# A change to a kernel

A Trainium2 kernel in raw Bass. Each change is traced through the code before it is run; then its result is given, and at the end why.

## The inputs

From the reference program:

~~~python
kernel_name = 'mk_gnn_resnorm_d1_gnn_r16_0762b3'
~~~

The reference program's inputs, by name, type and shape:

~~~text
x: float32 [512, 768]
src: int32 [16896]
dst: int32 [16896]
L0_gnn_W1: float32 [768, 6144]
L0_gnn_a_src1: float32 [8, 768]
L0_gnn_a_dst1: float32 [8, 768]
L0_gnn_b1: float32 [6144]
L0_gnn_W2: float32 [6144, 768]
L0_gnn_a_src2: float32 [1, 768]
L0_gnn_a_dst2: float32 [1, 768]
L0_gnn_b2: float32 [768]
~~~

## The kernel

This version passes the check below. Lines that stand in the diff are not repeated here, as marked.

~~~python
import concourse.bass as bass
from concourse import mybir
from contextlib import ExitStack
def gat_resnorm_kernel(nc, x, xT, src, dst, W1, as1, ad1, b1c, W2, as2, ad2, b2, out):
    f32, f32r, bf16 = mybir.dt.float32, mybir.dt.float32r, mybir.dt.bfloat16
    i32, f16 = mybir.dt.int32, mybir.dt.float16
    ALU, ACT = mybir.AluOpType, mybir.ActivationFunctionType
    N, D, H, E = 512, 768, 8, 16896
    NT, FT = N // 128, D // 128
    HALF = D // 2
    EJ = E // 128
    GROUPS = [27, 27, 26, 26, 26]
# ... lines 13 to 19 stand in the diff
    with ctx:
        def sem(name):
            s = ctx.enter_context(nc.semaphore(name))
            count[name] = 0
            return (name, s)
        def put(eng, waits, fn, done=None, by=1):
            for w in waits:
                if w is None:
                    continue
                (name, s), v = w
                if seen.get((eng, name), 0) < v:
                    seen[eng, name] = v
                    queue[eng].append(lambda e, s=s, v=v: e.wait_ge(s, v))
            if done is None:
                queue[eng].append(lambda e: fn())
                return None
            count[done[0]] += by
            queue[eng].append(lambda e: fn().then_inc(done[1], by))
            return (done, count[done[0]])
        def sb(name, shape, dt, where=ctx):
            return where.enter_context(nc.sbuf_tensor(name, shape, dt))
        V, A, G, T, S = nc.vector, nc.scalar, nc.gpsimd, nc.tensor, nc.sync
        xTh = sb("xTh", [128, FT, N], f32r)
        xTl = sb("xTl", [128, FT, N], f32r)
        CT = sb("CT", [128, NT, N], f32)
        Mk = sb("Mk", [128, NT, N], bf16)
        Wr = sb("Wr", [128, NR, D], f32)
        W2h = sb("W2h", [128, N2, D], f32r)
        W2l = sb("W2l", [128, N2, D], f32r)
        h32 = sb("h32", [128, 2, D], f32)
        hh = sb("hh", [128, NT, D], f32r)
        hl = sb("hl", [128, NT, D], f32r)
        abc = sb("abc", [128, 2, 2, D], f32)
        rb = sb("rb", [128, N], f32)
        idn = sb("idn", [128, 128], f32)
        oner = sb("oner", [128, 128], f32r)
        b1s = sb("b1s", [128, H * FT], f32)
        asd = sb("asd", [128, 2, 2, NT], f32)
        amx = sb("amx", [128, NT], f32)
        zm = sb("zm", [128, NT], f32)
        mc = sb("mc", [128, NT], f32)
        junk = sb("junk", [128, D], bf16)
        with ExitStack() as c1:
            W1h = sb("W1h", [128, FT, D], f32r, c1)
            W1l = sb("W1l", [128, FT, D], f32r, c1)
        c2 = ctx.enter_context(ExitStack())
        xr = sb("xr", [128, NT, D], f32, c2)
        res = sb("res", [128, NT, D], f32, c2)
        b2b = sb("b2b", [128, D], f32, c2)
        a2b = sb("a2b", [128, 2, D], f32, c2)
        st6 = sb("st6", [128, NT, 2, 6], f32, c2)
        mv = sb("mv", [128, NT, 2], f32, c2)
        rs = sb("rs", [128, NT, 2], f32, c2)
# ... lines 73 to 79 stand in the diff
            t2 = sb("t2", [128, EJ], i32, c3)
            t3 = sb("t3", [128, EJ], i32, c3)
# ... lines 82 to 87 stand in the diff
            ohs = sb("ohs", [128, OHR, 256], bf16, c3)
            ji = sb("ji", [128, 2, 2, N], i32, c3)
            jf = sb("jf", [128, 2, 2, N], i32, c3)
            cnt = sb("cnt", [128, 2, 2, N], i32, c3)
# ... lines 92 to 101 stand in the diff
            return [(O[t][:, 0:512], 0, 512), (O[4 + t // 2][:, 256 * (t % 2):256 * (t % 2) + 256], 512, 768)]
        ring = {"k": 0, "rel": [None, None]}
        def bank():
# ... lines 105 to 141 stand in the diff
        def split_w2(h, k):
            n, m = load_raw(W2[D * h + 128 * k:D * h + 128 * k + 128, :])
            q = w2["n"] % N2
            w2["n"] += 1
            mh = put("act", [m, w2["free"][q]], lambda: A.copy(W2h[:, q, :], Wr[:, n, :]), s_w2h)
            ml = put("pool", [m, mh, w2["free"][q]],
                     lambda: G.tensor_tensor(W2l[:, q, :], Wr[:, n, :], W2h[:, q, :].bitcast(f32), ALU.subtract), s_w2l)
            raw["free"][n] = ml
            w2_m[h, k] = (q, [mh, ml])
        abc_m, as_done = {}, {}
        def load_abc(h):
            abc_m[h] = [
                put("sp", [as_done.get(h - 2)],
                    lambda a=a, i=i: S.dma_start(abc[:, h % 2, i, :], a[h:h + 1, :].broadcast_to([128, D])),
                    s_abc[2 * (h % 2) + i], 16)
                for i, a in enumerate((as1, ad1))]
        m_io = put("pool", [], lambda: G.iota(ioi[:, :], pattern=[[1, N]], base=0, channel_multiplier=0), s_io)
        m_oner = put("pool", [], lambda: G.memset(oner[:, :].bitcast(f32), 1.0), s_cst)
        m_z = put("pool", [], lambda: G.memset(idn[:, :], 0.0), s_cst)
        m_idn = put("pool", [m_z], lambda: G.affine_select(
            out=idn[:, :], in_=idn[:, :], compare_op=ALU.not_equal, fill=1.0, base=0,
            pattern=[[-1, 128]], channel_multiplier=1), s_cst)
        m_iof = put("dve", [m_io], lambda: V.tensor_copy(iof[:, :], ioi[:, :]), s_iof)
        m_df = put("dve", [m_dst], lambda: V.tensor_copy(df[:, :], di[:, :]), s_key)
        put("dve", [m_src], lambda: V.tensor_scalar(t1[:, :], si[:, :], 127, None, ALU.bitwise_and), s_key)
        m_t2 = put("dve", [], lambda: V.tensor_scalar(t2[:, :], si[:, :], 1, 128, ALU.logical_shift_right, ALU.bitwise_and), s_key)
# ... lines 168 to 177 stand in the diff
        for k in range(FT):
# ... lines 179 to 185 stand in the diff
                m_ji[g] = put("act", [m_grp[g], m_jf.get(g - 2)],
                              lambda b=b: A.copy(ji[:, g % 2, b, :], O[2 * (g % 2) + b][:, :]), s_ji)
            to = cnt if g == 0 else jf
            m_jf[g] = None
            put("dve", [m_ji[g], m_cnt.get(g - 1)], lambda: V.tensor_scalar(
# ... lines 191 to 246 stand in the diff
                mk = put("pe", [rel, m, m_idn], lambda t=t: T.transpose(
                    bk[:, 128 * t:128 * t + 128], col[:, t:t + 1].broadcast_to([128, 128]), idn[:, :]),
                    s_bc if t == NT - 1 else None)
            return k, bk, mk
        def scores_1(h):
            par = h % 2
# ... lines 253 to 266 stand in the diff
                out=mc[:, :], in0=zm[:, :], scalar=SLOPE, in1=zm[:, :], op0=ALU.mult, op1=ALU.max), s_mc)
            for t in range(NT):
                mL[t] = put("dve", [mL[t]], lambda t=t: V.scalar_tensor_tensor(
                    out=L[:, t, :], in0=L[:, t, :], scalar=SLOPE, in1=L[:, t, :], op0=ALU.mult, op1=ALU.max), s_lk)
            P_m[h] = (mL, mm)
        def scores_2(h):
            mL, mm = P_m[h]
            km, bm, m_m = bcast(mc, mm)
            exps = []
            for t in range(NT):
                ms = put("dve", [mL[t], m_m], lambda t=t: V.tensor_tensor(L[:, t, :], L[:, t, :], bm[:, :], ALU.subtract), s_sub)
                exps.append(put("act", [ms], lambda t=t: A.activation(L[:, t, :], L[:, t, :], ACT.Exp), s_exp))
            ring["rel"][km] = ms
            P_m[h] = []
            for t in range(NT):
                mp = put("dve", [exps[t]], lambda t=t: V.scalar_tensor_tensor(
                    out=L[:, t, :], in0=L[:, t, :], scalar=1.0, in1=CT[:, t, :], op0=ALU.min, op1=ALU.mult), s_P)
                mh = put("act", [mp, A_done.get(h - 1)], lambda t=t: A.copy(Ph[:, t, :], L[:, t, :]), s_Ph)
# ... lines 285 to 297 stand in the diff
        y_m = {}
        def stage_A(h, c):
            k, bk, rel = bank()
            for t in range(NT):
                passes = ((hh, Ph, [hh_m[h, t], P_m[h][t][0]]), (hh, Pl, [P_m[h][t][1]]), (hl, Ph, [hl_m[h, t]]))
                for p, (ha, pa, ws) in enumerate(passes):
                    m = put("pe", [rel, *ws], lambda ha=ha, pa=pa, t=t, p=p: T.matmul(
                        bk[:, :], ha[:, t, 128 * c:128 * c + 128], pa[:, t, :],
# ... lines 306 to 418 stand in the diff
        outv = out.rearrange("(t p) f -> p t f", p=128)
        mr_m = {}
# ... lines 421 to 430 stand in the diff
            for i, (ob, lo, hi) in enumerate(pieces):
                mr = put("dve", [m, m_dn, m_xb, hl_m[H, d]], lambda d=d, ob=ob, lo=lo, hi=hi: V.scalar_tensor_tensor(
                    out=res[:, d, lo:hi], in0=ob, scalar=dn[:, d, 0:1], in1=xr[:, d, lo:hi], op0=ALU.mult, op1=ALU.add), s_res)
            mr_m[d] = mr
            for i in range(2):
# ... lines 436 to 442 stand in the diff
            last = put("sp", [mf], lambda d=d: S.dma_start(outv[:, d, :], res[:, d, :]), s_out, 16)
        queue["sp"].append(lambda e: e.wait_ge(last[0][1], last[1]))
        with nc.Block() as block:
            def run(name):
                def body(e):
                    for step in queue[name]:
                        step(e)
                return body
            block.sync(run("sp"))
            block.scalar(run("act"))
            block.vector(run("dve"))
            block.gpsimd(run("pool"))
            block.tensor(run("pe"))
def kernel(**inputs):
    import numpy as np
    import concourse.bacc as bacc
    from concourse import mybir as mb
    from concourse.bass_utils import run_bass_kernel_spmd
    nc = bacc.Bacc("TRN2", target_bir_lowering=False, num_devices=1)
    p = "L0_gnn_"
    x = np.asarray(inputs["x"])
    b1 = np.asarray(inputs[p + "b1"])
    given = [("x", x), ("xT", x.T), ("src", inputs["src"]), ("dst", inputs["dst"]), ("W1", inputs[p + "W1"]),
             ("as1", inputs[p + "a_src1"]), ("ad1", inputs[p + "a_dst1"]), ("b1c", b1.reshape(48, 128).T),
             ("W2", inputs[p + "W2"]), ("as2", inputs[p + "a_src2"]), ("ad2", inputs[p + "a_dst2"]),
             ("b2", inputs[p + "b2"])]
    arrays, args = {}, []
    for name, a in given:
        a = np.ascontiguousarray(np.asarray(a))
        arrays[f"in_{name}"] = a
        args.append(nc.dram_tensor(f"in_{name}", a.shape, mb.dt.from_np(a.dtype), kind="ExternalInput").ap())
    o = nc.dram_tensor("out_0", (512, 768), mb.dt.float32, kind="ExternalOutput").ap()
    gat_resnorm_kernel(nc, *args, o)
    r = run_bass_kernel_spmd(nc, [arrays], core_ids=[0])
    return r.results[0]["out_0"]
~~~

## The check

Each version is built for the chip and then run in the instruction-level simulator with its race detector on. The run must end, and the outputs must be finite and agree with the reference within bounds. A version can fail by a data race, a semaphore race, a deadlock, NaN or inf, wrong values, a read of memory that it has not written, or a refusal by the build. The simulator fills memory that was never written with NaN and refuses most reads of bytes that still belong to an earlier tile.

## Change 1, to the kernel above

~~~diff
--- before.py
+++ after.py
@@ -13,7 +13,7 @@
     OHR = 8
     FIELD = 4096
     SLOPE, EPS, LN_EPS, BIG = 0.2, 1e-16, 1e-5, 1e30
-    NR, N2 = 5, 3
+    NR, N2, NY, LASTC = 5, 4, 3, 3
     queue = {"sp": [], "act": [], "dve": [], "pool": [], "pe": []}
     count, seen = {}, {}
     ctx = ExitStack()
@@ -73,7 +73,6 @@
         dn = sb("dn", [128, NT, 2], f32, c2)
         sb("pad", [128, 9216 - (2 * NT * D + 3 * D + NT * 12 + 3 * NT * 2)], f32, c2)
         with ExitStack() as c3:
-            xTr = sb("xTr", [128, FT, N], f32, c3)
             si = sb("si", [128, EJ], i32, c3)
             di = sb("di", [128, EJ], i32, c3)
             t1 = sb("t1", [128, EJ], i32, c3)
@@ -82,6 +81,9 @@
             df = sb("df", [128, EJ], f32, c3)
             uf = sb("uf", [128, EJ], f32, c3)
             wf = sb("wf", [128, EJ], f32, c3)
+            nuf = sb("nuf", [128, EJ], f32, c3)
+            nwf = sb("nwf", [128, EJ], f32, c3)
+            dist = sb("dist", [128, 2, 256], f16, c3)
             ioi = sb("ioi", [128, N], i32, c3)
             iof = sb("iof", [128, N], f16, c3)
             ohd = sb("ohd", [128, OHR, N], bf16, c3)
@@ -92,10 +94,11 @@
         L = sb("L", [128, NT, N], f32)
         Ph = sb("Ph", [128, NT, N], f32r)
         Pl = sb("Pl", [128, NT, N], f32r)
-        y = sb("y", [128, 2, N], f32)
-        ex = sb("ex", [128, 2, N], f32)
+        y2 = sb("y2", [128, N], f32)
         gh = sb("gh", [128, FT, N], f32r)
         gl = sb("gl", [128, FT, N], f32r)
+        ys = [L[:, 0, :], L[:, 1, :], y2[:, :]]
+        exs = [L[:, 2, :], L[:, 3, :]]
         O = [ctx.enter_context(nc.psum_tensor(f"O{i}", [128, 512], f32)) for i in range(6)]
         R = [ctx.enter_context(nc.psum_tensor(f"R{i}", [128, 512], f32)) for i in range(2)]
         def Ocols(t):
@@ -105,37 +108,37 @@
             k = ring["k"] % 2
             ring["k"] += 1
             return k, R[k], ring["rel"][k]
-        s_edge, s_xT, s_b1, s_out = sem("s_edge"), sem("s_xT"), sem("s_b1"), sem("s_out")
+        s_edge, s_b1, s_out = sem("s_edge"), sem("s_b1"), sem("s_out")
         s_edg2 = sem("s_edg2")
         s_wr = [sem(f"s_wr{i}") for i in range(NR)]
         s_abc = [sem(f"s_abc{i}") for i in range(4)]
         s_xr, s_b2, s_a2 = sem("s_xr"), sem("s_b2"), [sem("s_a20"), sem("s_a21")]
         s_io, s_cst, s_iof, s_key = sem("s_io"), sem("s_cst"), sem("s_iof"), sem("s_key")
-        s_oh, s_hist, s_ji, s_jf, s_cnt, s_CT = (sem(n) for n in ("s_oh", "s_hist", "s_ji", "s_jf", "s_cnt", "s_CT"))
+        s_ds, s_os, s_oh, s_hist, s_ji, s_jf, s_cnt, s_CT = (sem(n) for n in ("s_ds", "s_os", "s_oh", "s_hist", "s_ji", "s_jf", "s_cnt", "s_CT"))
         s_CTt, s_mk = sem("s_CTt"), sem("s_mk")
-        s_xh, s_xl, s_w1h, s_w1l, s_w2h, s_w2l = (sem(n) for n in ("s_xh", "s_xl", "s_w1h", "s_w1l", "s_w2h", "s_w2l"))
+        s_w1d, s_xh, s_xl, s_w1h, s_w1l, s_w2h, s_w2l = (sem(n) for n in ("s_w1d", "s_xh", "s_xl", "s_w1h", "s_w1l", "s_w2h", "s_w2l"))
         s_B, s_h32, s_hh, s_hl, s_asd = (sem(n) for n in ("s_B", "s_h32", "s_hh", "s_hl", "s_asd"))
-        s_lk, s_bc, s_amx, s_zm, s_mc, s_L, s_sub, s_exp = (sem(n) for n in ("s_lk", "s_bc", "s_amx", "s_zm", "s_mc", "s_L", "s_sub", "s_exp"))
+        s_sm, s_lk, s_bc, s_amx, s_zm, s_mc, s_L, s_sub, s_exp = (sem(n) for n in ("s_sm", "s_lk", "s_bc", "s_amx", "s_zm", "s_mc", "s_L", "s_sub", "s_exp"))
         s_P, s_Ph, s_Pl, s_den, s_rb0, s_rb = (sem(n) for n in ("s_P", "s_Ph", "s_Pl", "s_den", "s_rb0", "s_rb"))
         s_A, s_y, s_ex, s_em, s_g, s_gh, s_gl, s_C = (sem(n) for n in ("s_A", "s_y", "s_ex", "s_em", "s_g", "s_gh", "s_gl", "s_C"))
         s_xb, s_D, s_dn, s_res, s_st, s_mv, s_rs, s_fin = (sem(n) for n in ("s_xb", "s_D", "s_dn", "s_res", "s_st", "s_mv", "s_rs", "s_fin"))
         m_src = put("sp", [], lambda: S.dma_start(si[:, :], src.rearrange("(p j) -> p j", p=128)), s_edge, 16)
         m_dst = put("sp", [], lambda: S.dma_start(di[:, :], dst.rearrange("(p j) -> p j", p=128)), s_edg2, 16)
-        m_xT = put("sp", [], lambda: S.dma_start(xTr[:, :, :], xT.rearrange("(t p) n -> p t n", p=128)), s_xT, 16)
         m_b1 = put("sp", [], lambda: S.dma_start(b1s[:, :], b1c), s_b1, 16)
         raw = {"n": 0, "free": [None] * NR}
-        def load_raw(rows):
+        def load_raw(rows, width=D):
             n = raw["n"] % NR
             raw["n"] += 1
-            m = put("sp", [raw["free"][n]], lambda: S.dma_start(Wr[:, n, :], rows), s_wr[n], 16)
+            m = put("sp", [raw["free"][n]], lambda: S.dma_start(Wr[:, n, 0:width], rows), s_wr[n], 16)
             return n, m
         w1_m, w2_m = {}, {}
         B_done, C_done, A_done = {}, {}, {}
-        def split_w1(h, k):
+        def split_w1(h, k, low="pool"):
             n, m = load_raw(W1[128 * k:128 * k + 128, D * h:D * h + D])
             mh = put("act", [m, B_done.get(h - 1)], lambda: A.copy(W1h[:, k, :], Wr[:, n, :]), s_w1h)
-            ml = put("pool", [m, mh, B_done.get(h - 1)],
-                     lambda: G.tensor_tensor(W1l[:, k, :], Wr[:, n, :], W1h[:, k, :].bitcast(f32), ALU.subtract), s_w1l)
+            eng = G if low == "pool" else V
+            ml = put(low, [m, mh, B_done.get(h - 1)],
+                     lambda: eng.tensor_tensor(W1l[:, k, :], Wr[:, n, :], W1h[:, k, :].bitcast(f32), ALU.subtract), s_w1l if low == "pool" else s_w1d)
             raw["free"][n] = ml
             w1_m[h, k] = [mh, ml]
         w2 = {"n": 0, "free": [None] * N2}
@@ -168,10 +171,13 @@
         m_t3 = put("dve", [], lambda: V.tensor_scalar(t3[:, :], si[:, :], 7, 1, ALU.logical_shift_right, ALU.bitwise_and), s_key)
         put("dve", [m_t2], lambda: V.tensor_tensor(uf[:, :], t1[:, :], t2[:, :], ALU.add), s_key)
         m_key = put("dve", [m_t3], lambda: V.tensor_scalar(wf[:, :], t3[:, :], float(FIELD - 1), 1.0, ALU.mult, ALU.add), s_key)
+        m_nu = put("dve", [m_key], lambda: V.tensor_scalar(nuf[:, :], uf[:, :], -1.0, None, ALU.mult), s_key)
+        m_nw = put("dve", [m_key], lambda: V.tensor_scalar(nwf[:, :], wf[:, :], -1.0, None, ALU.mult), s_key)
         def split_x(k):
-            mh = put("act", [m_xT], lambda: A.copy(xTh[:, k, :], xTr[:, k, :]), s_xh)
-            ml = put("pool", [mh, m_xT], lambda: G.tensor_tensor(
-                xTl[:, k, :], xTr[:, k, :], xTh[:, k, :].bitcast(f32), ALU.subtract), s_xl)
+            n, m = load_raw(xT[128 * k:128 * k + 128, :], N)
+            mh = put("act", [m], lambda: A.copy(xTh[:, k, :], Wr[:, n, 0:N]), s_xh)
+            ml = raw["free"][n] = put("pool", [mh, m], lambda: G.tensor_tensor(
+                xTl[:, k, :], Wr[:, n, 0:N], xTh[:, k, :].bitcast(f32), ALU.subtract), s_xl)
             return mh, ml
         load_abc(0)
         x_m = []
@@ -179,7 +185,7 @@
             x_m.append(split_x(k))
             split_w1(0, k)
         hist = {}
-        j = 0
+        j, m_act = 0, [None, None]
         m_ji, m_jf, m_cnt, m_grp = {}, {}, {}, {}
         def decode(g):
             for b in range(2):
@@ -191,56 +197,63 @@
                 to[:, 0, :, :], ji[:, g % 2, :, :], FIELD - 1, None, ALU.bitwise_and), s_jf)
             m_jf[g] = put("dve", [], lambda: V.tensor_scalar(
                 to[:, 1, :, :], ji[:, g % 2, :, :], 12, None, ALU.logical_shift_right), s_jf)
-            if g:
+            if 0 < g < len(GROUPS) - 1:
                 m_cnt[g] = put("pool", [m_jf[g], m_jf[0], m_cnt.get(g - 1)], lambda: G.tensor_tensor(
                     cnt[:, :, :, :], cnt[:, :, :, :], jf[:, :, :, :], ALU.add), s_cnt)
         for g, size in enumerate(GROUPS):
             for b in range(size):
                 r = j % OHR
-                put("dve", [m_iof, m_df, hist.get(j - OHR)], lambda r=r, j=j: V.tensor_scalar(
+                m_oh = put("dve", [m_iof, m_df, hist.get(j - OHR)], lambda r=r, j=j: V.tensor_scalar(
                     ohd[:, r, :], iof[:, :], df[:, j:j + 1], None, ALU.is_equal), s_oh)
-                m_oh = put("dve", [m_key], lambda r=r, j=j: V.tensor_scalar(
-                    ohs[:, r, :], iof[:, 0:256], uf[:, j:j + 1], wf[:, j:j + 1], ALU.is_equal, ALU.mult), s_oh)
+                if j % 3 == 2:
+                    z = (j // 3) % 2
+                    m_ds = put("act", [m_iof, m_nw, m_act[z]], lambda z=z, j=j: A.activation(
+                        dist[:, z, :], iof[:, 0:256], ACT.Abs, bias=nuf[:, j:j + 1], scale=1.0), s_ds)
+                    m_os = m_act[z] = put("act", [m_ds, hist.get(j - OHR)], lambda z=z, r=r, j=j: A.activation(
+                        ohs[:, r, :], dist[:, z, :], ACT.Relu, bias=wf[:, j:j + 1], scale=nwf[:, j:j + 1]), s_os)
+                else:
+                    m_os = put("dve", [m_key], lambda r=r, j=j: V.tensor_scalar(
+                        ohs[:, r, :], iof[:, 0:256], uf[:, j:j + 1], wf[:, j:j + 1], ALU.is_equal, ALU.mult), s_oh)
                 for q in range(2):
-                    hist[j] = put("pe", [m_oh, m_ji.get(g - 2)], lambda r=r, q=q, g=g, b=b, size=size: T.matmul(
+                    hist[j] = put("pe", [m_oh, m_os, m_ji.get(g - 2)], lambda r=r, q=q, g=g, b=b, size=size: T.matmul(
                         O[2 * (g % 2) + q][:, :], ohs[:, r, 128 * q:128 * q + 128], ohd[:, r, :],
                         start=(b == 0), stop=(b == size - 1)), s_hist)
                 j += 1
                 if b == 8 and g:
                     decode(g - 1)
             m_grp[g] = hist[j - 1]
+        sm_m, L_free = {}, [None, None]
         hl_m, hh_m, h32_free, asd_m, P_m, rb_m = {}, {}, [None, None], {}, {}, {}
-        pl_m, gh_m, gl_m, y_free, ex_free = {}, {}, {}, [None, None], [None, None]
-        def split_h(h, t, slot, get, a_ap, m_a):
-            mhh = put("act", slot + [A_done.get(h - 1)], lambda: A.copy(hh[:, t, :], get), s_hh)
-            par = h % 2
+        pl_m, gh_m, gl_m, y_free, ex_free = {}, {}, {}, [None] * NY, [None, None]
+        def sums_h(h, t, ready, get, a_ap, m_a):
             for i in range(2):
-                m = put("dve", slot + [m_a[i], A_done.get(h - 1) if i == 0 else as_done.get("junk")], lambda i=i: V.tensor_tensor_reduce(
-                    out=(hl[:, t, :], junk[:, :])[i], in0=get, in1=a_ap[:, i, :], op0=ALU.mult, op1=ALU.add, scale=1.0, scalar=0.0,
-                    accum_out=asd[:, par, i, t:t + 1]), s_asd)
-            asd_m[h] = m
-            as_done[h] = as_done["junk"] = m
-            mhl = put("dve", [mhh, m, A_done.get(h - 1)], lambda: V.tensor_tensor(
+                m = put("dve", [ready, m_a[i], as_done.get("junk")], lambda i=i: V.tensor_tensor_reduce(
+                    out=junk[:, :], in0=get, in1=a_ap[:, i, :], op0=ALU.mult, op1=ALU.add, scale=1.0, scalar=0.0,
+                    accum_out=asd[:, h % 2, i, t:t + 1]), s_asd)
+                as_done["junk"] = m
+            asd_m[h] = as_done[h] = m
+        def split_h(h, t, ready, get):
+            hh_m[h, t] = put("act", [ready, A_done.get(h - 1)], lambda: A.copy(hh[:, t, :], get), s_hh)
+            hl_m[h, t] = put("dve", [hh_m[h, t], A_done.get(h - 1)], lambda: V.tensor_tensor(
                 hl[:, t, :], get, hh[:, t, :].bitcast(f32), ALU.subtract), s_hl)
-            hh_m[h, t], hl_m[h, t] = mhh, mhl
-            return mhl
-        def stage_B(h, t):
-            ev = []
-            for c in range(2):
-                k, bk, rel = bank()
-                for f in range(FT):
-                    passes = ((xTh, W1h), (xTh, W1l), (xTl, W1h))
-                    for p, (xa, wa) in enumerate(passes):
-                        m = put("pe", [rel, *x_m[f], *w1_m[h, f]], lambda bk=bk, c=c, xa=xa, wa=wa, f=f, p=p: T.matmul(
-                            bk[:, 0:HALF], xa[:, f, 128 * t:128 * t + 128], wa[:, f, HALF * c:HALF * c + HALF],
-                            start=(f == 0 and p == 0), stop=(f == FT - 1 and p == 2)),
-                            s_B if (f == FT - 1 and p == 2) else None)
-                B_done[h] = m
-                e = put("act", [m, h32_free[t % 2]], lambda bk=bk, c=c: A.copy(
-                    h32[:, t % 2, HALF * c:HALF * c + HALF], bk[:, 0:HALF]), s_h32)
-                ring["rel"][k] = e
-                ev.append(e)
-            h32_free[t % 2] = split_h(h, t, [e], h32[:, t % 2, :], abc[:, h % 2, :, :], abc_m[h])
+        h32_m = {}
+        def half_B(h, t, c):
+            k, bk, rel = bank()
+            for f in range(FT):
+                for p, (xa, wa) in enumerate(((xTh, W1h), (xTh, W1l), (xTl, W1h))):
+                    end = f == FT - 1 and p == 2
+                    m = put("pe", [rel, *x_m[f], w1_m[h, f][0], w1_m[h, f][1] if p else None],
+                            lambda xa=xa, wa=wa, f=f, p=p, end=end: T.matmul(
+                                bk[:, 0:HALF], xa[:, f, 128 * t:128 * t + 128], wa[:, f, HALF * c:HALF * c + HALF],
+                                start=(f == 0 and p == 0), stop=end), s_B if end else None)
+            B_done[h] = m
+            h32_m[h, t] = ring["rel"][k] = put("act", [m, h32_free[t % 2]], lambda: A.copy(
+                h32[:, t % 2, HALF * c:HALF * c + HALF], bk[:, 0:HALF]), s_h32)
+        def sums_B(h, t):
+            sums_h(h, t, h32_m[h, t], h32[:, t % 2, :], abc[:, h % 2, :, :], abc_m[h])
+        def split_B(h, t):
+            split_h(h, t, h32_m[h, t], h32[:, t % 2, :])
+            h32_free[t % 2] = hl_m[h, t]
         def bcast(col, m):
             k, bk, rel = bank()
             for t in range(NT):
@@ -253,14 +266,14 @@
             ks, bs, ms = bcast(asd[:, par, 0, :], asd_m[h])
             kd, bd, md = bcast(asd[:, par, 1, :], asd_m[h])
             for t in range(NT):
-                m = put("dve", [ms, m_mk, A_done.get(h - 1)], lambda t=t: V.tensor_tensor_reduce(
+                m = put("dve", [ms, m_mk[t], A_done.get(h - 1)], lambda t=t: V.tensor_tensor_reduce(
                     out=Pl[:, t, :], in0=bs[:, :], in1=Mk[:, t, :], op0=ALU.add, op1=ALU.max, scale=1.0, scalar=-3e38,
                     accum_out=amx[:, t:t + 1]), s_amx)
             ring["rel"][ks] = m
             mz = put("dve", [m], lambda: V.tensor_tensor(zm[:, :], amx[:, :], asd[:, par, 1, :], ALU.add), s_zm)
             mL = []
             for t in range(NT):
-                mL.append(put("act", [md, m_CT, pl_m.get(h - 1)], lambda t=t: A.activation(
+                mL.append(put("act", [md, m_CT, *L_free], lambda t=t: A.activation(
                     L[:, t, :], bd[:, :], ACT.Identity, bias=asd[:, par, 0, t:t + 1], scale=1.0), s_L))
             ring["rel"][kd] = mL[-1]
             mm = put("dve", [mz], lambda: V.scalar_tensor_tensor(
@@ -285,13 +298,15 @@
                 pl_m[h] = put("pool", [mp, mh, A_done.get(h - 1)], lambda t=t: G.tensor_tensor(
                     Pl[:, t, :], L[:, t, :], Ph[:, t, :].bitcast(f32), ALU.subtract), s_Pl)
                 P_m[h].append((mh, pl_m[h]))
+            sm = None
+            for a, b in ((0, 1), (2, 3), (0, 2)):
+                sm = put("pool", [P_m[h][a][0], P_m[h][b][0], sm], lambda a=a, b=b: G.tensor_tensor(
+                    L[:, a, :], L[:, a, :], L[:, b, :], ALU.add), s_sm)
+            sm_m[h] = sm
         def denom(h):
             k, bk, rel = bank()
-            for t in range(NT):
-                for i, p in enumerate((Ph, Pl)):
-                    m = put("pe", [rel, P_m[h][t][i], m_oner], lambda t=t, i=i, p=p: T.matmul(
-                        bk[:, :], oner[:, :], p[:, t, :], start=(t == 0 and i == 0), stop=(t == NT - 1 and i == 1)),
-                        s_den if (t == NT - 1 and i == 1) else None)
+            m = put("pe", [rel, sm_m[h], m_oner], lambda: T.matmul(
+                bk[:, :], oner[:, :].bitcast(f32), L[:, 0, :], start=True, stop=True), s_den)
             m0 = put("dve", [m], lambda: V.tensor_scalar(rb[:, :], bk[:, :], EPS, None, ALU.add), s_rb0)
             ring["rel"][k] = m0
             rb_m[h] = put("dve", [m0], lambda: V.reciprocal(rb[:, :], rb[:, :]), s_rb)
@@ -306,113 +321,150 @@
                         start=(t == 0 and p == 0), stop=(t == NT - 1 and p == 2)),
                         s_A if (t == NT - 1 and p == 2) else None)
             A_done[h] = m
-            i = c % 2
-            my = put("dve", [m, rb_m[h], y_free[i]], lambda: V.tensor_tensor(y[:, i, :], bk[:, :], rb[:, :], ALU.mult), s_y)
+            my = put("dve", [m, rb_m[h], y_free[c % NY]], lambda: V.tensor_tensor(ys[c % NY], bk[:, :], rb[:, :], ALU.mult), s_y)
             ring["rel"][k] = my
             col = h * FT + c
-            y_m[h, c] = put("act", [my, m_b1, ex_free[i]], lambda: A.activation(
-                ex[:, i, :], y[:, i, :], ACT.Exp, bias=b1s[:, col:col + 1], scale=1.0), s_ex)
+            y_m[h, c] = put("act", [my, m_b1, ex_free[c % 2]], lambda: A.activation(
+                exs[c % 2], ys[c % NY], ACT.Exp, bias=b1s[:, col:col + 1], scale=1.0), s_ex)
         def elu(h, c):
-            i = c % 2
+            yt, et = ys[c % NY], exs[c % 2]
             col = h * FT + c
-            me = put("dve", [y_m[h, c]], lambda: V.tensor_scalar(ex[:, i, :], ex[:, i, :], 1.0, 1.0, ALU.min, ALU.subtract), s_em)
+            me = put("dve", [y_m[h, c]], lambda: V.tensor_scalar(et, et, 1.0, 1.0, ALU.min, ALU.subtract), s_em)
             mg = put("dve", [me, m_b1], lambda: V.scalar_tensor_tensor(
-                out=y[:, i, :], in0=y[:, i, :], scalar=b1s[:, col:col + 1], in1=ex[:, i, :], op0=ALU.add, op1=ALU.max), s_g)
-            ex_free[i] = mg
-            gh_m[h, c] = put("act", [mg, C_done.get((h - 1, c))], lambda: A.copy(gh[:, c, :], y[:, i, :]), s_gh)
-            gl_m[h, c] = put("pool", [mg, gh_m[h, c], C_done.get((h - 1, c))], lambda: G.tensor_tensor(
-                gl[:, c, :], y[:, i, :], gh[:, c, :].bitcast(f32), ALU.subtract), s_gl)
-            y_free[i] = gl_m[h, c]
-        def stage_C(h, c):
+                out=yt, in0=yt, scalar=b1s[:, col:col + 1], in1=et, op0=ALU.add, op1=ALU.max), s_g)
+            ex_free[c % 2] = L_free[1] = mg
+            gh_m[h, c] = put("act", [mg, C_done.get((h - 1, c))], lambda: A.copy(gh[:, c, :], yt), s_gh)
+        def elu_low(h, c):
+            gl_m[h, c] = put("dve", [gh_m[h, c], C_done.get((h - 1, c))], lambda: V.tensor_tensor(
+                gl[:, c, :], ys[c % NY], gh[:, c, :].bitcast(f32), ALU.subtract), s_gl)
+            y_free[c % NY] = L_free[0] = gl_m[h, c]
+        PIECES = [[p for t in (0, 1) for p in [(t, *Ocols(t)[1])]], [(0, *Ocols(0)[0])], [(1, *Ocols(1)[0])],
+                  [p for t in (2, 3) for p in [(t, *Ocols(t)[1])]], [(2, *Ocols(2)[0])], [(3, *Ocols(3)[0])]]
+        bank_m = {}
+        def stage_C(h, c, only=None):
             q, ws = w2_m[h, c]
             for p, (ga, wa) in enumerate(((gh, W2h), (gh, W2l), (gl, W2h))):
-                for t in range(NT):
-                    for i, (ob, lo, hi) in enumerate(Ocols(t)):
+                for n, group in enumerate(PIECES):
+                    for t, ob, lo, hi in group:
+                        if only not in (None, n):
+                            continue
                         first, last = (h == 0 and c == 0 and p == 0), (h == H - 1 and c == FT - 1 and p == 2)
-                        end = p == 2 and t == NT - 1 and i == 1
-                        m = put("pe", [*ws, gh_m[h, c], gl_m[h, c] if p == 2 else None, m_mk],
-                                lambda ga=ga, wa=wa, t=t, ob=ob, lo=lo, hi=hi, i=i, first=first, last=last: T.matmul(
+                        m = put("pe", [ws[0], ws[1] if p else None, gh_m[h, c], gl_m[h, c] if p == 2 else None, m_mk[NT - 1]],
+                                lambda ga=ga, wa=wa, t=t, ob=ob, lo=lo, hi=hi, first=first, last=last: T.matmul(
                                     ob, ga[:, c, 128 * t:128 * t + 128], wa[:, q, lo:hi],
-                                    start=first and (i == 0 or t % 2 == 0), stop=last, skip_group_check=True),
-                                s_C if end else None)
-            C_done[h, c] = m
-            w2["free"][q] = m
-        for h in range(H + 1):
-            if h < H:
+                                    start=first and (hi - lo == 512 or t % 2 == 0), stop=last, skip_group_check=True),
+                                s_C if p == 2 and t == group[-1][0] and n == (5 if only is None else only) else None)
+            C_done[h, c] = w2["free"][q] = m
+            if only is not None:
+                bank_m[only] = m
+        def counts_end():
+            g = len(GROUPS) - 1
+            decode(g)
+            cv = CT[:, :, :].rearrange("p (b f) n -> p f b n", f=2)
+            for i in range(2):
+                m = put("dve", [m_cnt[g - 1], m_jf[g]], lambda i=i: V.tensor_tensor(
+                    cv[:, i, :, :], cnt[:, i, :, :], jf[:, i, :, :], ALU.add), s_CT)
+            return m
+        def masks():
+            out_m = []
+            for d in range(NT):
+                for s in range(NT):
+                    m = put("pe", [m_CT, m_idn, m_ji[len(GROUPS) - 1]], lambda d=d, s=s: T.transpose(
+                        O[d][:, 128 * s:128 * s + 128], CT[:, s, 128 * d:128 * d + 128], idn[:, :]),
+                        s_CTt if s == NT - 1 else None)
+                out_m.append(put("dve", [m], lambda d=d: V.tensor_scalar(
+                    Mk[:, d, :], O[d][:, :], 0.0, -BIG, ALU.is_equal, ALU.mult), s_mk))
+            return out_m
+        def mix(h, splits):
+            for c in range(FT):
+                stage_A(h, c)
+                if c > 1:
+                    elu_low(h, c - 2)
+                if c:
+                    elu(h, c - 1)
+                if c < len(splits):
+                    splits[c][0](*splits[c][1:])
+            elu(h, FT - 1)
+            elu_low(h, FT - 2)
+            elu_low(h, FT - 1)
+        load_abc(1)
+        for t in range(NT):
+            for c in range(2):
+                half_B(0, t, c)
+            sums_B(0, t)
+            split_B(0, t)
+            if t == 0:
+                m_CT = counts_end()
+            if t == 2:
+                m_mk = masks()
+        for k in range(FT):
+            split_w1(1, k, "dve" if k % 2 else "pool")
+        scores_1(0)
+        half_B(1, 0, 0)
+        scores_2(0)
+        half_B(1, 0, 1)
+        sums_B(1, 0)
+        half_B(1, 1, 0)
+        half_B(1, 1, 1)
+        denom(0)
+        sums_B(1, 1)
+        mix(0, [(split_w2, 0, t) for t in range(N2)])
+        for h in range(1, H):
+            if h + 1 < H:
+                load_abc(h + 1)
+            for t in range(NT):
+                if h > 1 or t > 1:
+                    for c in range(2):
+                        half_B(h, t, c)
+                    sums_B(h, t)
+                split_B(h, t)
+                if h > 1:
+                    split_w2(h - 1, t)
+            stage_C(h - 1, 0)
+            scores_1(h)
+            split_w2(h - 1, 4)
+            stage_C(h - 1, 1)
+            split_w2(h - 1, 5)
+            scores_2(h)
+            for c in range(2, FT):
+                stage_C(h - 1, c)
                 if h + 1 < H:
-                    load_abc(h + 1)
-                for t in range(NT):
-                    stage_B(h, t)
-                    if h and t < N2:
-                        split_w2(h - 1, t)
-                    if h == 0 and t == 0:
-                        decode(len(GROUPS) - 1)
-                        cv = CT[:, :, :].rearrange("p (b f) n -> p f b n", f=2)
-                        put("dve", [m_cnt[len(GROUPS) - 1]], lambda: V.tensor_copy(cv[:, 0, :, :], cnt[:, 0, :, :]), s_CT)
-                        m_CT = put("dve", [], lambda: V.tensor_copy(cv[:, 1, :, :], cnt[:, 1, :, :]), s_CT)
-                    if h == 0 and t == 2:
-                        for d in range(NT):
-                            for s in range(NT):
-                                m = put("pe", [m_CT, m_idn, m_ji[len(GROUPS) - 1]], lambda d=d, s=s: T.transpose(
-                                    O[d][:, 128 * s:128 * s + 128], CT[:, s, 128 * d:128 * d + 128], idn[:, :]),
-                                    s_CTt if s == NT - 1 else None)
-                            m_mk = put("dve", [m], lambda d=d: V.tensor_scalar(
-                                Mk[:, d, :], O[d][:, :], 0.0, -BIG, ALU.is_equal, ALU.mult), s_mk)
-            if h < H and h == 0:
-                scores_1(0)
-                scores_2(0)
-                for k in range(FT):
-                    split_w1(1, k)
-                denom(0)
-            if h:
-                for c in range(FT):
-                    stage_C(h - 1, c)
-                    if h < H:
-                        if c == 0:
-                            scores_1(h)
-                        if c == 1:
-                            scores_2(h)
-                        if h + 1 < H and c >= 3:
-                            split_w1(h + 1, c - 3)
-                    if c + N2 < FT:
-                        split_w2(h - 1, c + N2)
-                if h < H:
-                    denom(h)
-            if h < H:
-                for c in range(FT):
-                    stage_A(h, c)
-                    if c:
-                        elu(h, c - 1)
-                    if h and h + 1 < H and c >= 2 and c - 2 < 3:
-                        split_w1(h + 1, c + 1)
-                elu(h, FT - 1)
-                if h == H - 1:
-                    for t in range(N2):
-                        split_w2(h, t)
+                    split_w1(h + 1, c - 2)
+            denom(h)
+            if h + 1 < H:
+                mix(h, [(split_w1, h + 1, 4), (split_w1, h + 1, 5)])
+            else:
+                mix(h, [(split_w2, h, t) for t in range(N2)])
         b7 = B_done[H - 1]
         m_xr = put("sp", [b7], lambda: S.dma_start(xr[:, :, :], x.rearrange("(t p) f -> p t f", p=128)), s_xr, 16)
         m_b2 = put("sp", [b7], lambda: S.dma_start(b2b[:, :], b2.unsqueeze(0).broadcast_to([128, D])), s_b2, 16)
         m_a2 = [put("sp", [b7], lambda i=i, a=a: S.dma_start(a2b[:, i, :], a[0:1, :].broadcast_to([128, D])), s_a2[i], 16)
                 for i, a in enumerate((as2, ad2))]
+        for c in range(LASTC):
+            stage_C(H - 1, c)
+            if c + 4 < FT:
+                split_w2(H - 1, c + 4)
         for t in range(NT):
             m_xb = put("dve", [m_xr, m_b2], lambda t=t: V.tensor_tensor(xr[:, t, :], xr[:, t, :], b2b[:, :], ALU.add), s_xb)
-        hdone = C_done[H - 1, FT - 1]
-        evs = []
-        for t in range(NT):
-            for ob, lo, hi in Ocols(t):
-                e = put("act", [hdone, b7], lambda t=t, ob=ob, lo=lo, hi=hi: A.copy(res[:, t, lo:hi], ob), s_h32)
-            evs.append(e)
-            split_h(H, t, [e], res[:, t, :], a2b, m_a2)
+        evs = {}
+        for n in range(6):
+            for c in range(LASTC, FT):
+                stage_C(H - 1, c, only=n)
+            if n in (0, 3):
+                continue
+            t = {1: 0, 2: 1, 4: 2, 5: 3}[n]
+            for (ob, lo, hi), nn in zip(Ocols(t), (n, 3 * (t // 2))):
+                evs[t] = put("act", [bank_m[nn], b7], lambda t=t, ob=ob, lo=lo, hi=hi: A.copy(res[:, t, lo:hi], ob), s_h32)
+            sums_h(H, t, evs[t], res[:, t, :], a2b, m_a2)
+            split_h(H, t, evs[t], res[:, t, :])
         scores_1(H)
         scores_2(H)
+        m_sq = put("act", [m_idn], lambda: A.activation(rs[:, 0, 0:1], idn[:, 0:1], ACT.Sqrt), s_rs)
         kd, bd, rel = bank()
-        for t in range(NT):
-            for i, p in enumerate((Ph, Pl)):
-                for d in range(NT):
-                    m = put("pe", [rel, P_m[H][t][i]], lambda t=t, i=i, p=p, d=d: T.matmul(
-                        bd[:, 2 * d:2 * d + 2], p[:, t, 128 * d:128 * d + 128], oner[:, 0:2],
-                        start=(t == 0 and i == 0 and d == 0), stop=(t == NT - 1 and i == 1), skip_group_check=True),
-                        s_den if (t == NT - 1 and i == 1 and d == NT - 1) else None)
+        for d in range(NT):
+            m = put("pe", [rel, sm_m[H], m_oner], lambda d=d: T.matmul(
+                bd[:, 2 * d:2 * d + 2], L[:, 0, 128 * d:128 * d + 128], oner[:, 0:2].bitcast(f32),
+                start=(d == 0), stop=True, skip_group_check=True), s_den if d == NT - 1 else None)
         dnf = dn[:, :, :].rearrange("p t c -> p (t c)")
         m0 = put("dve", [m], lambda: V.tensor_scalar(dnf, bd[:, 0:2 * NT], EPS, None, ALU.add), s_dn)
         m_dn = put("dve", [m0], lambda: V.reciprocal(dnf, dnf), s_dn)
@@ -421,10 +473,10 @@
         for d in range(NT):
             pieces = [(O[d][:, 0:512], 0, 512), (O[4 + d % 2][:, 0:256], 512, 768)]
             for t in range(NT):
-                for p, (pa, ha, ws) in enumerate(((Ph, hh, [hh_m[H, t]]), (Pl, hh, []), (Ph, hl, [hl_m[H, t]]))):
+                for p, (pa, ha, ws) in enumerate(((Ph, hh, [hh_m[H, t], P_m[H][t][0]]), (Pl, hh, [P_m[H][t][1]]), (Ph, hl, [hl_m[H, t]]))):
                     for i, (ob, lo, hi) in enumerate(pieces):
                         end = t == NT - 1 and p == 2
-                        m = put("pe", [evs[-1], mr_m.get(d - 2), *ws], lambda d=d, t=t, p=p, pa=pa, ha=ha, ob=ob, lo=lo, hi=hi, i=i, end=end: T.matmul(
+                        m = put("pe", [evs[NT - 1], mr_m.get(d - 2), *ws], lambda d=d, t=t, p=p, pa=pa, ha=ha, ob=ob, lo=lo, hi=hi, i=i, end=end: T.matmul(
                             ob, pa[:, t, 128 * d:128 * d + 128], ha[:, t, lo:hi],
                             start=(t == 0 and p == 0), stop=end),
                             s_D if end and i == 1 else None)
@@ -436,7 +488,7 @@
                 ms = put("dve", [mr], lambda d=d, i=i: V.bn_stats(st6[:, d, i, :], res[:, d, HALF * i:HALF * i + HALF]), s_st)
             mm = put("dve", [ms], lambda d=d: V.bn_aggr(mv[:, d, :], st6[:, d, :, :]), s_mv)
             mv1 = put("dve", [mm], lambda d=d: V.tensor_scalar(rs[:, d, 1:2], mv[:, d, 1:2], LN_EPS, None, ALU.add), s_mv)
-            m1 = put("act", [mv1], lambda d=d: A.activation(rs[:, d, 0:1], rs[:, d, 1:2], ACT.Sqrt), s_rs)
+            m1 = put("act", [mv1, m_sq], lambda d=d: A.activation(rs[:, d, 0:1], rs[:, d, 1:2], ACT.Sqrt), s_rs)
             m2 = put("dve", [m1], lambda d=d: V.reciprocal(rs[:, d, 1:2], rs[:, d, 0:1]), s_mv)
             mf = put("dve", [m2], lambda d=d: V.tensor_scalar(
                 res[:, d, :], res[:, d, :], mv[:, d, 0:1], rs[:, d, 1:2], ALU.subtract, ALU.mult), s_fin)
~~~

### Trace

1. Hunks in order:
- Constants: N2 goes 3 to 4; NY=3 and LASTC=3 are new.
- c3: `xTr` goes; `nuf`, `nwf`, `dist` come.
- `y`, `ex` become `ys`/`exs` over L plus `y2`.
- Semaphores s_ds, s_os, s_w1d, s_sm are new; s_xT goes.
- `load_raw` takes a width; `split_w1` may run on DVE; `split_x` loads through Wr.
- Every third source one-hot moves to ACT.
- Count accumulation skips the last group; `counts_end` adds jf.
- `sums_h`/`split_h` are separated; `half_B` replaces `stage_B`.
- `m_mk` is a list; L waits on `L_free`.
- Pool sums L for `denom`; `elu_low` runs on DVE.
- `stage_C` goes by PIECES; the schedule is rewritten.
- The tail gets per-bank evacuation, `m_sq`, an fp32 denominator and new D waits.

2. Space. W2h/W2l grow by 2*3072 = 6144 B. The later set was L, Ph, Pl (24576) + y, ex (8192) + gh, gl (24576) = 57344; now it is 24576+2048+24576 = 51200, 6144 less. c3 is 10*528+1024+2048+1024+8192+4096+3*8192 = 46240 B, below 51200. The peak equals the passing one.

3. Bytes shared by c3 and the later set. L lies over si through dist and ioi. Its first write is on ACT after `md, m_CT`; m_CT is the last DVE use of the edge data, and ACT's own reads of dist/nuf/nwf come before m_ji[4], which DVE waited before m_CT. Pl (over ohd's end, ohs, ji) is first written by DVE after `m_mk[t]`, which follows all hist matmuls through ji and CT. gh/gl lie over jf/cnt; Pool's last cnt add is waited on by `m_cnt[g - 1]` in counts_end, and gh follows DVE's mg. Ordered.

4. ACT one-hot. dist = |iof - uf|, integers up to 255, exact in f16. Relu(wf - wf*dist) gives wf (1 or 4096) at dist 0 and 0 elsewhere, exact in bf16. Does ACT read wf or nuf too soon? m_ds waits m_nw, the last s_key increment after uf, wf, nuf. Slot reuse: j=2, z=0; j=5, z=1; j=8, z=0 waits m_act[0]. ohs[r] waits hist(j-8) on ACT, or through the ohd put just before it on DVE. The matmul waits `m_oh, m_os`. The per-partition scale and bias are legal ACT operands.

5. Counts. Group 0 decodes into cnt, groups 1 to 3 are added by Pool, and group 4 stays in jf. `decode(4)` waits m_cnt[3] before overwriting jf, and the CT adds wait m_jf[4]. All five groups are counted.

6. Raw ring. Twelve loads (x and W1) cycle five slots; each release is the low-half subtraction, which waited on mh and m. The DVE variant uses s_w1d, so no semaphore has two incrementing engines. W1l written by DVE for head 1 and by Pool for head 2 is separated by B_done[1]. Heads 2 to 7 get k=0..3 at c=2..5 and k=4,5 in mix, all after that head's half_B calls.

7. W2 ring of four. Slot q=(6h+k)%4; (h,4) reuses (h,0)'s slot and is split after stage_C(h,0) was traced; (h,5) comes after stage_C(h,1). (h,0) reuses (h-1,2), traced one loop earlier. At the tail c=0 and c=1 split 4 and 5 before c=3 needs them.

8. half_B/sums/split for head 1. Tiles 0 and 1 run early into h32; half_B(1,0) waits hl_m[0,2], and half_B(1,2) comes after split_B(1,0), waiting hl_m[1,0]. Is hh overwritten while stage_A(0) reads? split_B(1,0) is traced after mix(0) and waits A_done[0]. sums_B(1) writes asd parity 1, while scores_1(0) reads parity 0. For head 2, parity 0 is rewritten by DVE after its leaky step waited on mL, hence on the bias reads and the broadcasts.

9. L as scratch. The Pool sums wait the Ph copies of both tiles, and each waits the previous sum. `denom` waits sm_m. The first `ys[0]` write waits rb_m, which follows PE's read of L[:,0]; exs writes follow my. In mix, c=3 needs gl of c=0, traced at c=2; c=5 needs gl of c=2, traced at c=4; exs at c needs mg of c-2, traced at c-1. No cycle. Next head's ACT writes wait `L_free` = last gl and last mg; gl waits the gh copy. All readers are covered.

10. Denominator. Summing L over t and multiplying by fp32 ones equals the old Ph+Pl sum to rounding. The tail puts d at columns 2d with start only at d=0; the Trainium skill's PSUM page says the first flag clears the bank's bits, so later columns overwrite. Values hold.

11. stage_C pieces. Bank 4 holds t=0 then t=1; start falls on t=0 only (width 256, t even), and each 512-wide piece starts its own bank. With `only=None` the single increment is n=5, t=3, p=2, the last matmul. With `only=0` it falls at t=1. Matmuls finish in program order, as the TensorE page states, so bank_m[n] is sound. Tile 0 reads O0 and O4 after bank_m[1], bank_m[0], while PE writes O1; tile 2 uses n=4 and n=3. No bank is shared.

12. PE/ACT/DVE cycle across scores_1(0), half_B(1,0,0), scores_2(0)? half_B waits the amx release and the W1 splits, both queued earlier on DVE, ACT and Pool; the mc broadcast follows; exps come after the h32 copy on ACT. Every dependency points backwards in trace order, so no deadlock arises.

13. Tail. m_sq writes rs, over W1's bytes, on ACT after ACT has waited b7; m1 waits m_sq. The D matmuls regain the waits lost with the old denominator through P_m[H][t][0] and [1], and evs[3] covers all ACT reads of O. mr overwrites res[d] only after hl_m[H,d], which waited the hh copy.

14. No fault stands. The riskiest access is ys/exs written over L, closed by `rb_m[h]` on entry and `*L_free` on return. Residual risk is an unseen line or a builder rule on ACT's Abs. Forecast: the version should pass.

Verdict before the run: it passes the check (chance of passing: 87 in 100).

### Result

The version passed the check.

## Why change 1 passed

A near version failed with a data race:

~~~text
RaceCondition: Single-core race (core 0)
WRITE(W2h) without proper synchronization with prior op READ(W2h) which is Pool instruction #36, but this WRITE is only synchronized with Pool instructions through #35.
Prior Instruction I-2983 :  PL TensorTensor wait:S[s_w2h]>=2 out=[dt.float32r@W2l_set+768:[[3072, 128], [1, 768]]] in=[dt.float32@Wr_set+3072:[[3840, 128], [1, 768]], dt.float32@W2h_set+768:[[3072, 128], [1, 768]]] op=AluOpType.subtract  update:S[s_w2l]++1
Current Instruction I-680 : ACT TensorCopy wait:S[s_wr3]>=80 out=[dt.float32r@W2h_set+768:[[3072, 128], [1, 768]]] in=[dt.float32@Wr_set+2304:[[3840, 128], [1, 768]]]  update:S[s_w2h]++1
~~~

From that version to this one:

~~~diff
--- before.py
+++ after.py
@@ -354,5 +354,5 @@
                                     ob, ga[:, c, 128 * t:128 * t + 128], wa[:, q, lo:hi],
                                     start=first and (hi - lo == 512 or t % 2 == 0), stop=last, skip_group_check=True),
-                                s_C if p == 2 and (t, ob, lo, hi) is group[-1] and only in (n, None) and (only == n or n == 5) else None)
+                                s_C if p == 2 and t == group[-1][0] and n == (5 if only is None else only) else None)
             C_done[h, c] = w2["free"][q] = m
             if only is not None:
@@ -489,5 +489,5 @@
             mm = put("dve", [ms], lambda d=d: V.bn_aggr(mv[:, d, :], st6[:, d, :, :]), s_mv)
             mv1 = put("dve", [mm], lambda d=d: V.tensor_scalar(rs[:, d, 1:2], mv[:, d, 1:2], LN_EPS, None, ALU.add), s_mv)
-            m1 = put("act", [mv1], lambda d=d: A.activation(rs[:, d, 0:1], rs[:, d, 1:2], ACT.Sqrt), s_rs)
+            m1 = put("act", [mv1, m_sq], lambda d=d: A.activation(rs[:, d, 0:1], rs[:, d, 1:2], ACT.Sqrt), s_rs)
             m2 = put("dve", [m1], lambda d=d: V.reciprocal(rs[:, d, 1:2], rs[:, d, 0:1]), s_mv)
             mf = put("dve", [m2], lambda d=d: V.tensor_scalar(
~~~

The easiest break was slot reuse in the four-deep W2 ring. `mh` overwrites `W2h[:, q, :]` after waiting only for its load and `w2["free"][q]`, which is the last `put` of `stage_C`. By the code of `put`, `done=None` returns None and any wait on None is skipped. So that last matmul must carry `s_C`. The passing line gives it: `t == group[-1][0] and n == (5 if only is None else only)` is true at n=5, t=3, p=2, or at the end of the single piece asked for.

The near version tested `(t, ob, lo, hi) is group[-1]`. That builds a new tuple, never the stored object, so `s_C` was never incremented and `C_done`, `w2["free"]` and `bank_m` were all None. The message fits exactly. Slot 1 is `W2h_set+768`. The Pool read waits `s_w2h` >= 2, so it is split (0,1). The ACT write waits `s_wr3` >= 80, the fifth load into raw slot 3, which is split (0,5). In the passing version that write waits for stage_C(0,1), whose p>=1 matmuls waited `ws[1]`, the Pool subtraction. The missing order for the bank evacuations was not reported there; likely later races, not run.

On a chip. No chip run of this version is shown, and a pass in the simulator leaves that open.

The trace in hindsight. The forecast was right. Step 11 decided it: it evaluated the new `s_C` condition for n=5, t=3 and for `only=0`, and step 7's ring reuse rests on that increment. Step 7 is false for one head: "(h,0) reuses (h-1,2), traced one loop earlier". For head 7, `split_w2` runs inside `mix` of the same iteration h=7 that traced stage_C(6,2); it is still traced earlier, so the wait exists. Step 6 names the wrong head in "all after that head's half_B calls": the W1 splits for head h+1 are traced after head h's `half_B` calls and before head h+1's own, and the order through `B_done` holds. Step 7's "before c=3 needs them" should name c=4 and c=5, which read splits 4 and 5; the order holds there too. The space totals 57344, 51200 and 46240 recount correctly. The pass settles for the simulator the doubt about ACT's Abs and the reuse of L. No step needed a left-out line for its finding.

To carry over. When a completion increment becomes conditional, evaluate the condition for each call form and confirm that the final instruction really increments, because a helper that returns None without it silently removes every later wait. An `is` test against a freshly built tuple never holds.
